# A change to a kernel

A Trainium2 kernel in Tile for eight cores. Each change is traced through the code before it is run; then its result is given, and at the end why.

## The inputs

From the reference program:

~~~python
kernel_name = 'mk_conv_preact_d2_conv_nhwc768_r2_c73782'
~~~

The reference program's inputs, by name, type and shape, before any split over the cores:

~~~text
x: bfloat16 [2, 48, 48, 384]
L0_conv_registers: bfloat16 [16, 384]
L0_conv_qkv_w: bfloat16 [1152, 384]
L0_conv_qkv_b: bfloat16 [1152]
L0_conv_out_w: bfloat16 [384, 384]
L0_conv_out_b: bfloat16 [384]
L1_conv_qkv_w: bfloat16 [1152, 384]
L1_conv_qkv_b: bfloat16 [1152]
L1_conv_proj_w: bfloat16 [384, 384]
L1_conv_proj_b: bfloat16 [384]
L1_conv_rel_pos_h: bfloat16 [63, 32]
L1_conv_rel_pos_w: bfloat16 [63, 32]
~~~

## The kernel

This version passes the check below. Parts that the changes do not touch are left out, as marked.

~~~python
import contextlib
import numpy as np
import ml_dtypes
from concourse import bass, mybir
BF = mybir.dt.bfloat16
F32 = mybir.dt.float32
I32 = mybir.dt.int32
ALU = mybir.AluOpType
AF = mybir.ActivationFunctionType
AX = mybir.AxisListType
C = 384
NH = 12
TOK = 576
NTOK = 2304
BR, BC = 4, 16
NBLK = 9
NK = 236
KT = 118
SCALE = float(1.0 / np.sqrt(32.0))
# ... lines 20 to 41 left out
        for bi, (qr, qc, kr, kc) in enumerate(_blocks()):
# ... lines 43 to 64 left out
HEADROOM = 70.0
TINY = 1e-35
LOST = 1e-30
PAIRS = [(0, 1), (2, 3), (4, 5), (6, 7), (8, 9), (10, 11)]
ALLC = [list(range(8))]
def kernel(tc, ins, outs):
    nc = tc.nc
    consts = {
        "onehot": nc.inline_tensor(_onehot_np(), name="c_onehot"),
        "mask": nc.inline_tensor(_mask_np(), name="c_mask"),
        "group": nc.inline_tensor(_group_np(), name="c_group"),
        "ident": nc.inline_tensor(_blockones_np(), name="c_ident"),
    }
    pid = nc.partition_id()
    with tc.sbuf_pool(name="flags", bufs=1) as fp:
# ... lines 80 to 82 left out
        with tc.If(flag > 0):
            _forward(tc, ins, outs, consts, pid, None, True)
def _forward(tc, ins, outs, consts, pid, bad, slow):
    nc = tc.nc
    blocks = _blocks()
# ... lines 88 to 93 stand in the diff
        r0 = l0.enter_context(tc.sbuf_pool(name="r0", bufs=3))
        ps0 = l0.enter_context(tc.tile_pool(name="ps0", bufs=2, space=bass.MemoryType.PSUM))
# ... lines 96 to 98 left out
        def ps_m():
            return pools["p"].tile([128, 512], F32, name="M", tag="M", bufs=4 if pools["p"] is ps0 else 1)
        idb = per.tile([128, 256], BF, name="idb")
        nc.sync.dma_start(out=idb[:], in_=consts["ident"][:, :])
# ... lines 103 to 108 stand in the diff
            return kaug[h][:].rearrange("p (t c) -> p t c", t=6)
        xin = stage(7)[0:96]
        w0raw, w1raw = [stage(11), stage(10)], [stage(9), stage(8)]
        xh0 = p0.tile([72, 2, C], BF, name="xh0")
        xh1 = p0.tile([72, 2, C], BF, name="xh1")
# ... lines 114 to 116 left out
        nc.sync.dma_start(
            out=xh0[:],
            in_=xf[bass.ds(((pid + 7) & 7) * TOK + 432, 144), :].rearrange("(t p) c -> p t c", p=72),
        )
        nc.sync.dma_start(
            out=xh1[:],
            in_=xf[bass.ds(((pid + 1) & 7) * TOK, 144), :].rearrange("(t p) c -> p t c", p=72),
# ... lines 124 to 133 stand in the diff
        nc.sync.dma_start(out=regs[:], in_=ins["L0_conv_registers"][:, :])
        braw = p0.tile([24, 128], BF, name="braw")
# ... lines 136 to 140 left out
        mask = p0.tile([KT, NBLK, 128], BF, name="mask")
        nc.sync.dma_start(
            out=mask[:], in_=consts["mask"][bass.ds((pid & 3) * KT, KT), :].rearrange("p (a b) -> p a b", a=NBLK)
        )
        rph = p0.tile([63, 2, 4, 32], BF, name="rph")
# ... lines 146 to 151 stand in the diff
        sxb = [
            sxa[:, 0:512].bitcast(BF),
# ... lines 154 to 156 left out
        for kt in range(3):
            cs = slice(kt * 128, kt * 128 + 128)
            for t in range(6):
                nc.tensor.transpose(sxb[kt][:, 144 + 96 * t : 240 + 96 * t], xin[:, t, cs], ident[:96, :96])
        for kt in range(3):
            cs = slice(kt * 128, kt * 128 + 128)
# ... lines 163 to 180 stand in the diff
            y = pool.tile(shape, F32, name="y" + tag)
            t = pool.tile(shape, F32, name="t" + tag)
            nc.vector.tensor_scalar(
                y[:].bitcast(I32), v[:].bitcast(I32), -0.5, 1597463007.0, ALU.mult, ALU.add
            )
            for _ in range(3):
                nc.vector.tensor_tensor(t[:], y[:], y[:], ALU.mult)
                nc.vector.tensor_tensor(t[:], t[:], v[:], ALU.mult)
# ... lines 189 to 194 stand in the diff
                tot[:], allst[:, bass.ds(pid & 4, 4), 0:6].rearrange("p r f -> p f r"), AX.X, ALU.add
            )
            g = ps_m()
            for kt in range(3):
                nc.tensor.matmul(
                    g[0:32, 0:2], gall[:, 32 * kt : 32 * kt + 32], tot[:, 2 * kt : 2 * kt + 2],
                    start=kt == 0, stop=kt == 2,
# ... lines 202 to 207 stand in the diff
                    start=True, stop=True,
# ... lines 209 to 226 stand in the diff
            )
            cc.wait_inc(cc.sems[0], inc, acquire=[st0[:]])
        for kt in range(3):
            nc.scalar.copy(xraw[:, kt, :], sxb[kt][:, 0:864])
        def load_wt(raw, dst, engs, kts=range(3)):
            for kt in kts:
                s = ps_s2()
                sb = s[:].bitcast(BF)
# ... lines 235 to 239 left out
        w0 = p0.tile([128, 3, 1536], BF, name="w0")
        load_wt(w0raw, w0, [nc.scalar.copy, nc.vector.tensor_copy, nc.scalar.copy])
        bias = per.tile([128, 24], F32, name="bias")
        bcol = per.tile([128, 24], BF, name="bcol")
        m = ps_m()
        mb = m[:].bitcast(BF)
# ... lines 246 to 282 stand in the diff
        def gather(dst, src, bi, eng):
            _, _, kr, kc = blocks[bi]
            for kt in range(3):
                s = src[:, kt, 0:864].rearrange("p (r c) -> p r c", c=48)[:, kr : kr + 10, kc : kc + 22]
                eng.tensor_copy(dst[:, kt, 0:220].rearrange("p (r c) -> p r c", c=22), s)
            eng.tensor_copy(dst[:, :, 220:236], src[:, :, 864:880])
        for hg in range(3):
# ... lines 290 to 313 left out
            nc.scalar.activation(
# ... lines 315 to 317 left out
                bias=bias[:, hg : hg + 1],
            )
# ... lines 320 to 327 stand in the diff
            prod[:],
            amx[:, 0, :].unsqueeze(2).to_broadcast([128, 3, 4]),
            gall[:, 480:484].unsqueeze(1).to_broadcast([128, 3, 4]),
            ALU.mult,
        )
# ... lines 333 to 349 stand in the diff
            return q[:, qr : qr + 4, qc : qc + 16]
        def l0_scores(bi, kblk):
            ps = []
            for jj in range(2):
                s = ps_s2()
                s3 = s[:].rearrange("p (a b) -> p a b", a=2)
                for hg in range(3):
                    for t in range(2):
                        for j2 in range(2):
                            j = 2 * jj + j2
                            nc.tensor.matmul(
                                s3[:KT, j2, (hg * 2 + t) * 64 : (hg * 2 + t + 1) * 64],
                                kblk[32 * j : 32 * j + 32, hg, t * KT : t * KT + KT],
                                q_of(j, hg, bi),
# ... lines 364 to 370 stand in the diff
                nc.vector.tensor_tensor(pv, pv, mk, ALU.mult)
                ps.append(p)
            return ps
        def l0_scores_slow(bi, kblk):
            m = ps_m()
            mb = m[:].bitcast(BF)
            for t in range(2):
                nc.tensor.transpose(mb[0:64, t * 128 : t * 128 + KT], mask[:, bi, t * 64 : t * 64 + 64], ident[:KT, :KT])
            neg = r0.tile([64, NK], F32, name="negs", bufs=1)
            nc.vector.tensor_scalar(
                neg[:].rearrange("p (t k) -> p t k", t=2),
# ... lines 382 to 388 stand in the diff
                    P = slice(32 * j, 32 * j + 32)
                    nc.vector.tensor_copy(qc[P, :].rearrange("p (r c) -> p r c", c=16), q_of(j, hg, bi))
                    m = ps_m()
                    nc.tensor.matmul(m[0:64, 0:NK], qc[P, :], kblk[32 * j : 32 * j + 32, hg, :], start=True, stop=True)
                    sm = r0.tile([64, NK], F32, name="sms", bufs=2)
# ... lines 394 to 405 left out
        def l0_v(vs, t, xblk):
            m = ps_m()
            for kt in range(3):
                nc.tensor.matmul(
                    m[:KT, 0:C],
                    xblk[:, kt, t * KT : t * KT + KT],
                    w0[:, kt, 768:1152],
# ... lines 413 to 433 stand in the diff
                rc[:n, :], ov[:, :, 32], TINY, 3e38, ALU.max, ALU.min, accum_out=min0[:n, ip : ip + 1]
            )
            nc.vector.reciprocal(rc[:n, :], rc[:n, :])
            on = r0.tile([128, C], BF, name="on0")
            nc.vector.tensor_tensor(
                on[:n, :].rearrange("p (h e) -> p h e", e=32),
                ov[:, :, 0:32],
                rc[:n, :].unsqueeze(2).to_broadcast([n, NH, 32]),
                ALU.mult,
            )
            return on
        def l0_out(bis, on):
            n = 64 * len(bis)
            m = ps_m()
            mb = m[:].bitcast(BF)
            for kt in range(3):
                nc.tensor.transpose(mb[:, kt * 128 : kt * 128 + n], on[:n, kt * 128 : kt * 128 + 128], ident[:n, :n])
            ot_ = r0.tile([128, 3, 128], BF, name="oT0")
            nc.vector.tensor_copy(ot_[:, :, 0:n], mb[:, 0:384].rearrange("p (a b) -> p a b", a=3)[:, :, 0:n])
            m = ps_m()
            for ot in range(3):
                for kt in range(3):
                    nc.tensor.matmul(
                        m[:, ot * 128 : ot * 128 + n],
# ... lines 458 to 488 stand in the diff
                nc.tensor.transpose(
                    mb[:, n * 64 : n * 64 + 63], rph[:, n, :, :].rearrange("p a b -> p (a b)"), ident[:63, :63]
                )
            mr = mb[:, 0:128].rearrange("p (a b) -> p a b", a=2)
            nc.vector.tensor_copy(rev[:, :, 0:63], mr[:, :, 0:63])
            for n in range(2):
                r = rev[:, n, 0:63]
                ap = bass.AP(r.tensor, r.offset + 62, [list(r.ap[0]), [-1, 63]])
                nc.vector.tensor_copy(ext[:, n, 32:95], ap)
# ... lines 498 to 513 stand in the diff
            for n in range(2):
                nc.tensor.matmul(m[:, 64 * n : 64 * n + 63], bones, rq[:, n, 0:63], start=True, stop=True)
            nc.vector.tensor_reduce(
                relb[:], m[:, 0:128].rearrange("p (a b) -> p a b", a=2)[:, :, 0:63], AX.X, ALU.max
            )
        def l1_consts_ab(j):
            P = slice(32 * j, 32 * j + 32)
# ... lines 521 to 523 left out
            def last(s, n, w):
                return bass.AP(s.tensor, s.offset + 47, [list(s.ap[0]), [1, n], [0, w]])
            eng = nc.gpsimd
            hs, ws = exh[P, :], ext[P, 1, :]
            eng.tensor_copy(ab[P, 0:12, 32 * j : 32 * j + 32], ident[P, P].unsqueeze(1).to_broadcast([32, 12, 32]))
            eng.tensor_tensor(ab[P, 0:12, a : a + 32], win(hs, 12, 0, 32), last(hs, 12, 32), ALU.subtract)
# ... lines 530 to 582 stand in the diff
        pools["p"] = st.enter_context(tc.tile_pool(name="pp", bufs=1, space=bass.MemoryType.PSUM))
        def ps_s():
            return pools["p"].tile([128, 1536], F32, name="S", tag="S", bufs=2)
        def ps_o():
            return pools["p"].tile([128, 512], F32, name="O", tag="O")
        rs, nb = group_norm(st1, p1, "1", 1e-5)
        xq = p1.tile([128, 3, TOK], BF, name="xq")
# ... lines 590 to 609 stand in the diff
            s = ps_s()
# ... lines 611 to 619 left out
            nc.scalar.activation(
                qT[:, hg, :].rearrange("p (a b) -> p a b", a=2), halves(s), AF.Identity,
                scale=SCALE, bias=bq[:, hg : hg + 1],
            )
        v1 = p1.tile([128, 18, 6, 96], BF, name="v1")
# ... lines 625 to 628 left out
        def q_norm():
            nc.vector.tensor_tensor(xq[:], qT[:], qT[:], ALU.mult)
            for hg in range(3):
                s = ps_s()
                for hh in range(2):
                    nc.tensor.matmul(
                        s[:, hh * 512 : hh * 512 + 288], bones, xq[:, hg, hh * 288 : hh * 288 + 288],
# ... lines 636 to 642 stand in the diff
            for b0 in range(0, w, 512):
                b1 = min(w, b0 + 512)
                for kt in range(3):
                    nc.tensor.matmul(
                        ps[:, b0:b1],
                        w1[:, kt, C + hg * 128 : C + hg * 128 + 128],
                        xkf[:, kt, c0 + b0 : c0 + b1],
                        start=kt == 0,
                        stop=kt == 2,
                    )
            if on_act:
                nc.scalar.activation(kst[:, hg, c0:c1], ps[:, 0:w], AF.Identity, bias=bias[:, 15 + hg : 16 + hg])
            else:
                nc.vector.tensor_scalar(kst[:, hg, c0:c1], ps[:, 0:w], bias[:, 15 + hg : 16 + hg], None, ALU.add)
        def k_norm(hg, i, c0, c1, ps):
            w = c1 - c0
            sq = r1.tile([128, 1536], BF, name="p1t", tag="p1t", bufs=4)
            nc.vector.tensor_tensor(sq[:, 0:w], kst[:, hg, c0:c1], kst[:, hg, c0:c1], ALU.mult)
            for b0 in range(0, w, 512):
                b1 = min(w, b0 + 512)
                nc.tensor.matmul(ps[:, b0:b1], bones, sq[:, b0:b1], start=True, stop=True)
            nc.vector.tensor_reduce(km[:, hg, i : i + 1], ps[:, 0:w], AX.X, ALU.max)
        def k_shift(hg, n):
            v = p1.tile([128, 3], F32, name=f"v2{hg}")
            nc.vector.tensor_reduce(v[:, 0:1], km[:, hg, 0:n], AX.X, ALU.max)
            nc.vector.tensor_scalar(v[:, 1:3], relb[:], 4.0, None, ALU.mult)
            nc.vector.tensor_scalar(v[:], v[:], 1e-30, None, ALU.max)
            y = rsqrt(v, p1, f"k{hg}", [128, 3])
            nc.vector.tensor_tensor(v[:], v[:], y[:], ALU.mult)
            nc.vector.tensor_reduce(y[:, 0:1], v[:], AX.X, ALU.add)
            nc.vector.tensor_scalar(y[:, 0:1], y[:, 0:1], -1.02, None, ALU.mult)
            nc.vector.tensor_scalar(crow[:, hg, :], qn[:, hg, :], y[:, 0:1], HEADROOM, ALU.mult, ALU.add)
        def k_dma(hg):
            for j in range(4):
                P = slice(32 * j, 32 * j + 32)
                nc.sync.dma_start(out=kaug[4 * hg + j][P, :], in_=kst[P, hg, :])
        def c_dma(hg):
# ... lines 680 to 697 stand in the diff
            o4 = [b.rearrange("p (k r c) -> p k r c", k=3, r=12) for b in banks]
            Ps = [slice(32 * j, 32 * j + 32) for j in range(4)]
            q4 = [
                qT[P, :, :].rearrange("p k (r c) -> p k r c", c=48)[:, :, :, 12 * cq : 12 * cq + 12] for P in Ps
# ... lines 702 to 707 left out
            for cl in range(12):
                qw = 12 * cq + cl
                for j in range(4):
                    nc.tensor.matmul(
                        o4[j][:, :, :, cl], ab[Ps[j], 12 + 47 - qw, :], q4[j][:, :, :, cl],
                        start=False, stop=cl == 11,
# ... lines 714 to 722 stand in the diff
        k_dma(0)
        q_norm()
        for i, (c0, c1) in enumerate(CH):
            k_norm(0, i, c0, c1, ps_s())
        k_shift(0, 2)
# ... lines 728 to 753 stand in the diff
            tiles = []
            for ip, (h0, h1) in enumerate(PAIRS):
                units = [(tt, h) for tt in range(18) for h in (h0, h1)]
                for u0 in range(0, len(units), per_tile):
                    tiles.append((ip, units[u0 : u0 + per_tile]))
            os_, ps = {}, {}
            def spot(i):
                return (i // per_bank) * 512 + (i % per_bank) * n
# ... lines 762 to 769 stand in the diff
                            s[:, spot(i) : spot(i) + n],
                            kaug[h][:, tt * 128 : tt * 128 + 128],
                            qaug[:, h, q0 : q0 + n],
# ... lines 773 to 777 left out
                    p = r1.tile([128, 1536], BF, name="p1t", tag="p1t", bufs=4)
                    nc.scalar.activation(
                        p[:].rearrange("p (a b) -> p a b", a=3)[:, 0:nb_, 0:w],
                        s[:].rearrange("p (a b) -> p a b", a=3)[:, 0:nb_, 0:w],
# ... lines 782 to 787 stand in the diff
                    if ip not in os_:
# ... lines 789 to 796 stand in the diff
                            vw(tt, h),
                            p[:, spot(i) : spot(i) + n],
                            start=tt == 0,
                            stop=tt == 17,
# ... lines 801 to 812 stand in the diff
                        slow_head(q0, t0, min(128, n - t0), h, hb, o)
                done(ip, o)
        def slow_head(q0, t0, w, h, hb, o):
            mx = r1.tile([128, 2], F32, name="mxl")
# ... lines 817 to 829 left out
            for i, (c0, c1) in enumerate(CH):
                e = r1.tile([128, 1536], BF, name="p1t", tag="p1t", bufs=4)
                nc.scalar.activation(e[:w, 0 : c1 - c0], ss[i][:w, 0 : c1 - c0], AF.Exp, bias=nm[:w, :])
                for u in range(0, (c1 - c0) // 128, 2):
# ... lines 834 to 841 left out
                    for v in range(2):
                        tt = c0 // 128 + u + v
                        nc.tensor.matmul(
                            o[hb : hb + 64, t0 : t0 + w], vw(tt, h), pt[:, v, 0:w], start=tt == 0, stop=tt == 17
# ... lines 846 to 868 stand in the diff
                m = ps_m()
                for kt in range(3):
                    nc.tensor.matmul(
                        m[:w, 0:C], oT[:, kt, t * 128 : t * 128 + w], w1[:, kt, 1152:1536], start=kt == 0, stop=False
# ... lines 873 to 890 left out
            with tc.collective(
                replica_groups=ALLC, shared_outs=[d for d, _ in parts] + [flall[:]] * last, sems=1
            ) as cc:
                inc = 0
                for d, src in parts:
                    inc += cc.remote_dma_broadcast_einops(
                        d, src, remote_sem=cc.sems[0],
                        repeat="R p k f -> S p R k f" if len(src.shape) == 3 else "R p f -> S p R f",
                    )
                if last:
                    inc += cc.remote_dma_broadcast_einops(
                        flall[:], flg[:], remote_sem=cc.sems[0], repeat="R p f -> S p (R f)"
                    )
                cc.wait_inc(cc.sems[0], inc, acquire=[d for d, _ in parts] + [flall[:]] * last)
# ... lines 905 to 917 left out
~~~

## The check

Each version is built for the chip and then run in the instruction-level simulator with its race detector on. The run must end, and the outputs must be finite and agree with the reference within bounds. A version can fail by a data race, a semaphore race, a deadlock, NaN or inf, wrong values, a read of memory that it has not written, or a refusal by the build. The simulator fills memory that was never written with NaN and refuses most reads of bytes that still belong to an earlier tile. Tile gives a tile its slot at its first write; tiles of one tag take their slots in the order in which the code first writes them, while other ready work may be reordered; a deadlock over slots is found when the kernel is built. The race detector takes semaphore waits and drains, with what follows from them, as order. Queue order serves between TensorE's matmuls and transposes, except in the row-tile case below; on another engine it does not order a compute instruction's write after an earlier compute instruction's read, whatever the distance. It also counts as data races, when nothing orders them, two engines on one PSUM bank and 32-partition quadrant, reads included; two matmuls from different row tiles of one tiling mode into one bank and quadrant; and two Pool instructions in which different Q7 cores both read or both write the same 16 partitions, the cores being counted from each operand's start partition. A wait on an engine's compute instruction covers its earlier compute instructions. Most reads of SBUF or PSUM bytes last written under another tensor's name are refused, padding included.

## Change 1, to the kernel above

~~~diff
--- before.py
+++ after.py
@@ -88,6 +88,8 @@
     xf = ins["x"][:, :, :, :].rearrange("b h w c -> (b h w) c")
     of = outs[0][:, :, :, :].rearrange("b h w c -> (b h w) c")
     with contextlib.ExitStack() as st:
+        E = mybir.EngineType
+        st.enter_context(tc.manual_schedule(engines={E.PE, E.Activation, E.DVE, E.Pool}))
         per = st.enter_context(tc.sbuf_pool(name="per", bufs=1))
         l0 = contextlib.ExitStack()
         p0 = l0.enter_context(tc.sbuf_pool(name="p0", bufs=1))
@@ -103,6 +105,7 @@
         ident = idb[:, 0:128]
         bones = idb[:, 128:256]
         every = per.tile([128, 8, 3, TOK], BF, name="every")
+        every_r = every[:]
         scr = every[:].rearrange("p a b c -> p (a b c)")
         kaug = [per.tile([128, NTOK], BF, name=f"kaug{h}") for h in range(NH)]
         def stage(h):
@@ -124,10 +127,11 @@
         )
         def load_raw(eng, qkv, out, raw):
             src = ins[qkv][:, :].rearrange("(t p) c -> p t c", p=128)
-            eng.dma_start(out=raw[0][:, 0:6, :], in_=src[:, 0:6, :])
+            eng.dma_start(out=raw[0][:, 0:3, :], in_=src[:, 0:3, :])
+            eng.dma_start(out=raw[0][:, 3:6, :], in_=src[:, 3:6, :])
             eng.dma_start(out=raw[1][:, 0:3, :], in_=src[:, 6:9, :])
             eng.dma_start(out=raw[1][:, 3:6, :], in_=ins[out][:, :].rearrange("(t p) c -> p t c", p=128))
-        load_raw(nc.scalar, "L0_conv_qkv_w", "L0_conv_out_w", w0raw)
+        load_raw(nc.sync, "L0_conv_qkv_w", "L0_conv_out_w", w0raw)
         gall = per.tile([128, 484], F32, name="gall")
         nc.sync.dma_start(out=gall[:], in_=consts["group"][:, :])
         regs = p0.tile([16, C], BF, name="regs")
@@ -146,6 +150,14 @@
         for n, k in enumerate(("L1_conv_rel_pos_h", "L1_conv_rel_pos_w")):
             for j in range(4):
                 nc.sync.dma_start(out=rph[:, n, j, :], in_=ins[k][:, :])
+        ab = per.tile([128, 60, 128], BF, name="ab")
+        ones = per.tile([1, 128], BF, name="ones")
+        onesf = p0.tile([128, 128], F32, name="onesf")
+        v0 = p0.tile([KT, 8, NH, 33], BF, name="v0")
+        nc.gpsimd.memset(ones[:], 1.0)
+        nc.gpsimd.memset(onesf[:], -1.01 * SCALE)
+        nc.gpsimd.memset(v0[:, :, :, 32:33], 1.0)
+        nc.gpsimd.memset(ab[:], 0.0)
         xraw = p0.tile([128, 3, 864], BF, name="xraw")
         sxa = ps_s2()
         sxc = ps_m()
@@ -163,18 +175,14 @@
             for t in range(2):
                 nc.tensor.transpose(sxb[kt][:, 72 * t : 72 * t + 72], xh0[:, t, cs], ident[:72, :72])
                 nc.tensor.transpose(sxb[kt][:, 720 + 72 * t : 792 + 72 * t], xh1[:, t, cs], ident[:72, :72])
-        def chan_stats(chunks, pool, tag, ncol):
-            n = len(chunks(0))
-            bs = pool.tile([128, 3, n, 6], F32, name="bs" + tag)
+        def pack_stats(bs, pool, tag, ncol):
             mv = pool.tile([128, 3, 2], F32, name="mv" + tag)
             pay = pool.tile([128, ncol], F32, name="pay" + tag)
             p3 = pay[:, 0:6].rearrange("p (a b) -> p a b", b=2)
             for kt in range(3):
-                for i, ap in enumerate(chunks(kt)):
-                    nc.vector.bn_stats(bs[:, kt, i, :], ap)
                 nc.vector.bn_aggr(mv[:, kt, :], bs[:, kt, :, :].rearrange("p a b -> p (a b)"))
+            nc.vector.tensor_tensor(p3[:, :, 1], mv[:, :, 0], mv[:, :, 0], ALU.mult)
             nc.vector.tensor_copy(p3[:, :, 0], mv[:, :, 0])
-            nc.vector.tensor_tensor(p3[:, :, 1], mv[:, :, 0], mv[:, :, 0], ALU.mult)
             nc.vector.tensor_tensor(p3[:, :, 1], p3[:, :, 1], mv[:, :, 1], ALU.add)
             return pay
         def rsqrt(v, pool, tag, shape):
@@ -189,6 +197,10 @@
                 nc.vector.tensor_scalar(t[:], t[:], -0.5, 1.5, ALU.mult, ALU.add)
                 nc.vector.tensor_tensor(y[:], y[:], t[:], ALU.mult)
             return y
+        eps_t = {}
+        for e in (1e-5, 1e-30):
+            eps_t[e] = per.tile([128, 1], F32, name=f"eps{len(eps_t)}")
+            nc.vector.memset(eps_t[e][:], e)
         def group_norm(allst, pool, tag, eps):
             tot = pool.tile([128, 6], F32, name="tot" + tag)
             nc.vector.tensor_reduce(
@@ -202,6 +214,13 @@
                 )
             g32 = pool.tile([32, 2], F32, name="g32" + tag)
             nc.vector.tensor_scalar(g32[:], g[0:32, 0:2], 0.25, None, ALU.mult)
+            m, e2 = g32[:, 0:1], g32[:, 1:2]
+            v = pool.tile([32, 2], F32, name="v" + tag)
+            nc.vector.scalar_tensor_tensor(v[:, 0:1], m, m, e2, ALU.mult, ALU.subtract)
+            nc.vector.tensor_scalar(v[:, 0:1], v[:, 0:1], 0.0, None, ALU.min)
+            nc.scalar.activation(v[:, 0:1], v[:, 0:1], AF.Sqrt, scale=-1.0, bias=eps_t[eps][0:32, :])
+            nc.vector.reciprocal(g32[:, 1:2], v[:, 0:1])
+            nc.vector.scalar_tensor_tensor(g32[:, 0:1], m, -1.0, g32[:, 1:2], ALU.mult, ALU.mult)
             for ot in range(3):
                 nc.tensor.matmul(
                     g[:, 8 + 2 * ot : 10 + 2 * ot], gall[0:32, 96 + 128 * ot : 224 + 128 * ot], g32[:],
@@ -209,18 +228,14 @@
                 )
             gs = pool.tile([128, 3, 2], F32, name="gs" + tag)
             nc.vector.tensor_copy(gs[:], g[:, 8:14].rearrange("p (a b) -> p a b", a=3))
-            m, e2 = gs[:, :, 0], gs[:, :, 1]
-            v = pool.tile([128, 3], F32, name="v" + tag)
-            nc.vector.tensor_tensor(v[:], m, m, ALU.mult)
-            nc.vector.tensor_tensor(v[:], e2, v[:], ALU.subtract)
-            nc.vector.tensor_scalar(v[:], v[:], 0.0, eps, ALU.max, ALU.add)
-            y = rsqrt(v, pool, tag, [128, 3])
-            nb = pool.tile([128, 3], F32, name="nb" + tag)
-            nc.vector.scalar_tensor_tensor(nb[:], m, -1.0, y[:], ALU.mult, ALU.mult)
-            return y, nb
+            return gs[:, :, 1], gs[:, :, 0]
         st0 = per.tile([128, 8, 6], F32, name="st0")
         st1 = per.tile([128, 8, 7], F32, name="st1")
-        pay0 = chan_stats(lambda kt: [sxb[kt][:, 144:432], sxb[kt][:, 432:720]], p0, "0", 6)
+        bs0 = p0.tile([128, 3, 2, 6], F32, name="bs0")
+        for kt in range(3):
+            for i in range(2):
+                nc.vector.bn_stats(bs0[:, kt, i, :], sxb[kt][:, 144 + 288 * i : 432 + 288 * i])
+        pay0 = pack_stats(bs0, p0, "0", 6)
         with tc.collective(replica_groups=ALLC, shared_outs=[st0[:]], sems=1) as cc:
             inc = cc.remote_dma_broadcast_einops(
                 st0[:], pay0[:], remote_sem=cc.sems[0], repeat="R p f -> S p R f"
@@ -246,37 +261,30 @@
         nc.tensor.transpose(mb[:, 0:24], braw[:], ident[:24, :24])
         nc.vector.tensor_copy(bias[:], mb[:, 0:24])
         nc.vector.tensor_copy(bcol[:], mb[:, 0:24])
-        m = ps_m()
-        for ot in range(3):
-            for kt in range(3):
-                nc.tensor.matmul(
-                    m[:, ot : ot + 1],
-                    w0[:, kt, 1152 + ot * 128 : 1280 + ot * 128],
-                    bcol[:, 6 + kt : 7 + kt],
-                    start=kt == 0,
-                    stop=kt == 2,
-                )
-        ob0 = p0.tile([128, 3], F32, name="ob0")
-        nc.vector.tensor_tensor(ob0[:], m[:, 0:3], bias[:, 9:12], ALU.add)
-        rs, nb = group_norm(st0, p0, "0", 1e-5)
         xn = p0.tile([128, 3, 880], BF, name="xn")
-        for kt in range(3):
-            nc.vector.tensor_scalar(
-                xn[:, kt, 0:864], xraw[:, kt, :], rs[:, kt : kt + 1], nb[:, kt : kt + 1], ALU.mult, ALU.add
-            )
         m = ps_m()
         mb = m[:].bitcast(BF)
         for kt in range(3):
             nc.tensor.transpose(mb[:, 16 * kt : 16 * kt + 16], regs[:, kt * 128 : kt * 128 + 128], ident[:16, :16])
         nc.vector.tensor_copy(xn[:, :, 864:880], mb[:, 0:48].rearrange("p (a b) -> p a b", a=3))
-        for r in w1raw:
-            nc.vector.tensor_copy(r[0:1, 0, 0:1], xn[0:1, 2, 0:1])
-        load_raw(nc.sync, "L1_conv_qkv_w", "L1_conv_proj_w", w1raw)
-        def load_onehot(h):
-            nc.vector.tensor_copy(kaug[h][0:1, 0:1], xn[0:1, 2, 0:1])
-            nc.sync.dma_start(out=kaug[h][:], in_=consts["onehot"][h % 4, :, :])
-        for h in (0, 1, 2, 3, 4, 5, 6, 7, 10, 11):
-            load_onehot(h)
+        def bias_row(w, bv, bo, name):
+            m = ps_m()
+            for kt in range(3):
+                nc.tensor.matmul(
+                    m[0:1, 0:C], bcol[:, bv + kt : bv + kt + 1], w[:, kt, 1152:1536], start=kt == 0, stop=False
+                )
+            for kt in range(3):
+                nc.tensor.matmul(
+                    m[0:1, kt * 128 : kt * 128 + 128], bcol[:, bo + kt : bo + kt + 1], ident[:], start=False, stop=kt == 2
+                )
+            row = per.tile([1, C], BF, name=name)
+            nc.vector.tensor_copy(row[:], m[0:1, 0:C])
+            return row
+        rs, nb = group_norm(st0, p0, "0", 1e-5)
+        for kt in range(3):
+            nc.vector.tensor_scalar(
+                xn[:, kt, 0:864], xraw[:, kt, :], rs[:, kt : kt + 1], nb[:, kt : kt + 1], ALU.mult, ALU.add
+            )
         kall = p0.tile([128, 3, 880], BF, name="kall")
         qall = p0.tile([128, 3, TOK], BF, name="qall")
         amx = p0.tile([128, 2, 3], F32, name="amx")
@@ -320,8 +328,6 @@
             nc.vector.tensor_reduce(
                 amx[:, 1, hg : hg + 1], qall[:, hg, :], AX.X, ALU.max, apply_absolute_value=True
             )
-        onesf = p0.tile([128, 128], F32, name="onesf")
-        nc.gpsimd.memset(onesf[:], 1.0)
         prod = p0.tile([128, 3, 4], F32, name="prod")
         nc.vector.tensor_tensor(amx[:, 0, :], amx[:, 0, :], amx[:, 1, :], ALU.mult)
         nc.vector.tensor_tensor(
@@ -333,17 +339,25 @@
         m = ps_m()
         nc.tensor.matmul(m[:, 0:12], onesf[:], prod[:].rearrange("p a b -> p (a b)"), start=True, stop=True)
         shift0 = p0.tile([128, 1], F32, name="shift0")
-        nc.vector.tensor_reduce(shift0[:], m[:, 0:12], AX.X, ALU.max)
-        nc.vector.tensor_scalar(shift0[:], shift0[:], -1.01 * SCALE, HEADROOM, ALU.mult, ALU.add)
-        nc.vector.tensor_scalar(shift0[:], shift0[:], 0.0, None, ALU.min)
+        nc.vector.tensor_reduce(shift0[:], m[:, 0:12], AX.X, ALU.min)
+        nc.vector.tensor_scalar(shift0[:], shift0[:], HEADROOM, None, ALU.add)
         min0 = per.tile([128, 5], F32, name="min0")
         nc.vector.memset(min0[:], 1.0)
-        v0 = p0.tile([KT, 8, NH, 33], BF, name="v0")
-        nc.gpsimd.memset(v0[:, :, :, 32:33], 1.0)
         x1 = per.tile([128, 3, TOK], BF, name="x1")
-        xb1 = p0.tile([128, 3, TOK], F32, name="xb1")
-        for kt in range(3):
-            nc.vector.tensor_scalar(xb1[:, kt, :], xraw[:, kt, 144:720], ob0[:, kt : kt + 1], None, ALU.add)
+        xsend = per.tile([128, 3, TOK], BF, name="xsend")
+        kblks = {}
+        def load_kblk(bi):
+            kblks[bi] = r0.tile([128, 3, NK], BF, name="kblk")
+            gather(kblks[bi], kall, bi, nc.vector)
+        load_kblk(0)
+        for r in w1raw:
+            nc.vector.tensor_copy(r[0:1, 0, 0:1], xn[0:1, 2, 0:1])
+        load_raw(nc.sync, "L1_conv_qkv_w", "L1_conv_proj_w", w1raw)
+        def load_onehot(h):
+            nc.vector.tensor_copy(kaug[h][0:1, 0:1], xn[0:1, 2, 0:1])
+            nc.sync.dma_start(out=kaug[h][:], in_=consts["onehot"][h % 4, :, :])
+        for h in (0, 1, 2, 3, 4, 5, 6, 7, 10, 11):
+            load_onehot(h)
         def q_of(j, hg, bi):
             qr, qc, _, _ = blocks[bi]
             q = qall[32 * j : 32 * j + 32, hg, :].rearrange("p (r c) -> p r c", c=48)
@@ -364,7 +378,7 @@
                                 start=True,
                                 stop=True,
                             )
-                p = r0.tile([KT, 2, 384], BF, name="p0t", tag="p0t", bufs=8)
+                p = r0.tile([KT, 2, 384], BF, name="p0t", tag="p0t", bufs=6)
                 nc.scalar.activation(p[:], s3[:KT, :, 0:384], AF.Exp, scale=SCALE, bias=shift0[:KT, :])
                 pv = p[:].rearrange("p a (h b) -> p (a h) b", b=128)
                 mk = mask[:, bi, :].unsqueeze(1).to_broadcast([KT, 6, 128])
@@ -382,7 +396,7 @@
                 mb[0:64, 0:256].rearrange("p (t k) -> p t k", t=2)[:, :, 0:KT],
                 1e30, -1e30, ALU.mult, ALU.add,
             )
-            ps = [r0.tile([KT, 2, 384], BF, name="p0t", tag="p0t", bufs=8) for _ in range(2)]
+            ps = [r0.tile([KT, 2, 384], BF, name="p0t", tag="p0t", bufs=6) for _ in range(2)]
             for hg in range(3):
                 for j in range(4):
                     qc = r0.tile([128, 64], BF, name="qcs", bufs=2)
@@ -413,21 +427,20 @@
                     start=kt == 0,
                     stop=kt == 2,
                 )
-            nc.scalar.copy(v0[:, 2 * vs + t, :, 0:32], m[:KT, 0:C].rearrange("p (h e) -> p h e", e=32))
-        def l0_pv(ip, bis, pss):
-            n = 64 * len(bis)
-            o = ps_m()
-            for b2, bi in enumerate(bis):
-                for h in range(NH):
-                    hg, j = h // 4, h % 4
-                    for t in range(2):
-                        nc.tensor.matmul(
-                            o[64 * b2 : 64 * b2 + 64, 33 * h : 33 * h + 33],
-                            pss[b2][j // 2][:, j % 2, (hg * 2 + t) * 64 : (hg * 2 + t + 1) * 64],
-                            v0[:, 2 * (bi % 4) + t, h, :],
-                            start=t == 0,
-                            stop=t == 1,
-                        )
+            eng = nc.vector.tensor_copy if t else nc.scalar.copy
+            eng(v0[:, 2 * vs + t, :, 0:32], m[:KT, 0:C].rearrange("p (h e) -> p h e", e=32))
+        def l0_pv(o, b2, bi, ps):
+            for h in range(NH):
+                hg, j = h // 4, h % 4
+                for t in range(2):
+                    nc.tensor.matmul(
+                        o[64 * b2 : 64 * b2 + 64, 33 * h : 33 * h + 33],
+                        ps[j // 2][:, j % 2, (hg * 2 + t) * 64 : (hg * 2 + t + 1) * 64],
+                        v0[:, 2 * (bi % 4) + t, h, :],
+                        start=t == 0,
+                        stop=t == 1,
+                    )
+        def l0_norm(o, ip, n):
             ov = o[:n, 0 : 33 * NH].rearrange("p (h e) -> p h e", e=33)
             rc = r0.tile([128, NH], F32, name="rc0")
             nc.vector.tensor_scalar(
@@ -458,31 +471,29 @@
                         w0[:, kt, 1152 + ot * 128 : 1280 + ot * 128],
                         ot_[:, kt, 0:n],
                         start=kt == 0,
-                        stop=kt == 2,
-                    )
+                        stop=False,
+                    )
+                nc.tensor.matmul(
+                    m[:, ot * 128 : ot * 128 + n], ob0[:, ot * 128 : ot * 128 + 128], ones[:, 0:n], start=False, stop=True
+                )
             for b2, bi in enumerate(bis):
                 qr, qc, _, _ = blocks[bi]
                 def blk(ap):
                     return ap.rearrange("p k (r c) -> p k r c", c=48)[:, :, qr : qr + 4, qc : qc + 16]
                 a = m[:, 0:384].rearrange("p (k n) -> p k n", k=3)[:, :, 64 * b2 : 64 * b2 + 64]
                 nc.vector.tensor_tensor(
-                    blk(x1[:]), a.rearrange("p k (r c) -> p k r c", c=16), blk(xb1[:]), ALU.add
+                    blk(x1[:]), a.rearrange("p k (r c) -> p k r c", c=16), blk(xraw[:, :, 144:720]), ALU.add
                 )
         w1 = per.tile([128, 3, 1536], BF, name="w1")
-        ob1 = per.tile([1, C], BF, name="ob1")
-        ones = per.tile([1, 128], BF, name="ones")
         ext = per.tile([128, 2, 96], BF, name="ext")
         rev = per.tile([128, 2, 64], BF, name="rev")
         exh = per.tile([128, 60], BF, name="exh")
-        ab = per.tile([128, 60, 128], BF, name="ab")
         relb = per.tile([128, 2], F32, name="relb")
         def l1_consts_a():
             load_wt(w1raw, w1, [nc.scalar.copy, nc.vector.tensor_copy, nc.scalar.copy])
             load_onehot(8)
             load_onehot(9)
         def l1_consts_t():
-            nc.gpsimd.memset(ones[:], 1.0)
-            nc.gpsimd.memset(ab[:], 0.0)
             m = ps_m()
             mb = m[:].bitcast(BF)
             for n in range(2):
@@ -498,16 +509,6 @@
                 nc.vector.tensor_copy(ext[:, n, 0:32], rev[:, n, 62:63].to_broadcast([128, 32]))
             nc.vector.tensor_copy(exh[:, 0:59], ext[:, 0, bass.ds(36 - (pid & 3) * 12, 59)])
         def l1_consts_b():
-            m = ps_m()
-            for kt in range(3):
-                nc.tensor.matmul(
-                    m[0:1, 0:C], bcol[:, 18 + kt : 19 + kt], w1[:, kt, 1152:1536], start=kt == 0, stop=False
-                )
-            for kt in range(3):
-                nc.tensor.matmul(
-                    m[0:1, kt * 128 : kt * 128 + 128], bcol[:, 21 + kt : 22 + kt], ident[:], start=False, stop=kt == 2
-                )
-            nc.vector.tensor_copy(ob1[:], m[0:1, 0:C])
             rq = p0.tile([128, 2, 64], BF, name="rq")
             nc.vector.tensor_tensor(rq[:, :, 0:63], rev[:, :, 0:63], rev[:, :, 0:63], ALU.mult)
             m = ps_m()
@@ -530,53 +531,67 @@
             eng.tensor_tensor(ab[P, 0:12, d + 2 : d + 17], win(hs, 12, 32, 15), last(hs, 12, 15), ALU.subtract)
             eng.tensor_tensor(ab[P, 12:60, b : b + 32], win(ws, 48, 0, 32), last(ws, 48, 32), ALU.subtract)
             eng.tensor_tensor(ab[P, 12:60, d + 17 : d + 32], win(ws, 48, 32, 15), last(ws, 48, 15), ALU.subtract)
-        pairs0 = [(0, 1), (2, 3), (4, 5), (6, 7), (8,)]
-        pss, ons = {}, {}
         xblks = [r0.tile([128, 3, NK], BF, name="xblk", tag="xblk", bufs=NBLK) for _ in range(NBLK)]
+        l1_consts_t()
         for bi in range(NBLK):
             gather(xblks[bi], xn, bi, nc.gpsimd)
-        l1_consts_t()
         for j in range(4):
             l1_consts_ab(j)
         with tc.collective(replica_groups=ALLC, shared_outs=[st1[:], every[:]], sems=4) as cc:
             incs = []
             def send_rows(i):
                 t = slice(192 * i, 192 * i + 192)
+                nc.vector.tensor_copy(xsend[:, i, :].rearrange("p (k t) -> p k t", k=3), x1[:, :, t])
                 incs.append(
                     cc.remote_dma_broadcast_einops(
-                        every[:, :, :, t], x1[:, :, t], remote_sem=cc.sems[i], repeat="R p k f -> S p R k f"
+                        every_r[:, :, i, :], xsend[:, i, :], remote_sem=cc.sems[i], repeat="R p f -> S p R f"
                     )
                 )
-            for step in range(len(pairs0) + 2):
-                if step < len(pairs0):
-                    bis = pairs0[step]
-                    pss[step] = []
-                    for bi in bis:
-                        kblk = r0.tile([128, 3, NK], BF, name="kblk")
-                        gather(kblk, kall, bi, nc.vector)
-                        pss[step].append((l0_scores_slow if slow else l0_scores)(bi, kblk))
-                        l0_v(bi % 4, 0, xblks[bi])
-                        l0_v(bi % 4, 1, xblks[bi])
-                if 1 <= step <= len(pairs0):
-                    ons[step - 1] = l0_pv(step - 1, pairs0[step - 1], pss[step - 1])
-                if step >= 2:
-                    l0_out(pairs0[step - 2], ons[step - 2])
-                if step == 1:
-                    l1_consts_a()
-                if step == 3:
+            bs1 = per.tile([128, 3, 3, 6], F32, name="bs1")
+            def stats_rows(i):
+                for kt in range(3):
+                    nc.vector.bn_stats(bs1[:, kt, i, :], x1[:, kt, 192 * i : 192 * i + 192])
+            pss, outs_ = {}, []
+            for bi in range(NBLK + 1):
+                if bi < NBLK:
+                    if bi + 1 < NBLK:
+                        load_kblk(bi + 1)
+                    pss[bi] = (l0_scores_slow if slow else l0_scores)(bi, kblks[bi])
+                    l0_v(bi % 4, 0, xblks[bi])
+                    l0_v(bi % 4, 1, xblks[bi])
+                if bi == 0:
+                    ob0 = bias_row(w0, 6, 9, "ob0")
+                if bi == 1:
                     l1_consts_b()
-                    send_rows(0)
-                if step == 4:
-                    send_rows(1)
-            pay1 = chan_stats(lambda kt: [x1[:, kt, 192 * i : 192 * i + 192] for i in range(3)], per, "1", 7)
+                if bi >= 1:
+                    b = bi - 1
+                    if b % 2 == 0:
+                        o = ps_m()
+                    l0_pv(o, b % 2, b, pss.pop(b))
+                    if outs_:
+                        l0_out(*outs_.pop())
+                        if b == 4:
+                            send_rows(0)
+                            stats_rows(0)
+                        if b == 6:
+                            send_rows(1)
+                            stats_rows(1)
+                    if b % 2 == 1 or b == NBLK - 1:
+                        bis = (b - 1, b) if b % 2 else (b,)
+                        outs_.append((bis, l0_norm(o, b // 2, 64 * len(bis))))
+            l0_out(*outs_.pop())
+            stats_rows(2)
+            pay1 = pack_stats(bs1, per, "1", 7)
             nc.vector.tensor_reduce(pay1[:, 6:7], min0[:], AX.X, ALU.min)
             inc1 = cc.remote_dma_broadcast_einops(
                 st1[:], pay1[:], remote_sem=cc.sems[3], repeat="R p f -> S p R f"
             )
             send_rows(2)
+            l1_consts_a()
+            ob1 = bias_row(w1, 18, 21, "ob1")
             cc.wait_inc(cc.sems[3], inc1, acquire=[st1[:]])
             for i in range(3):
-                cc.wait_inc(cc.sems[i], incs[i], acquire=[every[:, :, :, 192 * i : 192 * i + 192]])
+                cc.wait_inc(cc.sems[i], incs[i], acquire=[every_r[:, :, i, :]])
         l0.close()
         p1 = st.enter_context(tc.sbuf_pool(name="p1", bufs=1))
         r1 = st.enter_context(tc.sbuf_pool(name="r1", bufs=2))
@@ -590,20 +605,19 @@
         xk = p1.tile([128, 3, 4, TOK], BF, name="xk")
         bq = p1.tile([128, 3], F32, name="bq")
         nc.vector.tensor_scalar(bq[:], bias[:, 12:15], SCALE, None, ALU.mult)
+        ev = every[:].rearrange("p s b (k t) -> p s b k t", k=3)
         for kt in range(3):
             nc.scalar.activation(
                 xq[:, kt, :], x1[:, kt, :], AF.Identity, scale=rs[:, kt : kt + 1], bias=nb[:, kt : kt + 1]
             )
             nc.vector.tensor_scalar(
-                xk[:, kt, :, :], every[:, bass.ds(pid & 4, 4), kt, :], rs[:, kt : kt + 1], nb[:, kt : kt + 1],
-                ALU.mult, ALU.add,
+                xk[:, kt, :, :].rearrange("p s (b t) -> p s b t", b=3), ev[:, bass.ds(pid & 4, 4), :, kt, :],
+                rs[:, kt : kt + 1], nb[:, kt : kt + 1], ALU.mult, ALU.add,
             )
         xkf = xk[:].rearrange("p k r t -> p k (r t)")
         kst = scr[:, 0:6912].rearrange("p (k t) -> p k t", k=3)
         qT = p1.tile([128, 3, TOK], BF, name="qT")
         qn = p1.tile([128, 3, TOK], BF, name="qn")
-        tiny = p1.tile([128, 1], F32, name="tiny")
-        nc.vector.memset(tiny[:], 1e-30)
         def halves(s):
             return s[:].rearrange("p (a b) -> p a b", a=3)[:, 0:2, 0:288]
         for hg in range(3):
@@ -636,7 +650,7 @@
                         start=True, stop=True,
                     )
                 nc.scalar.activation(
-                    qn[:, hg, :].rearrange("p (a b) -> p a b", a=2), halves(s), AF.Sqrt, bias=tiny[:]
+                    qn[:, hg, :].rearrange("p (a b) -> p a b", a=2), halves(s), AF.Sqrt, bias=eps_t[1e-30][:]
                 )
         def k_chunk(hg, c0, c1, ps, on_act):
             w = c1 - c0
@@ -680,18 +694,21 @@
             for j in range(4):
                 d = 32 * ((j + 3) % 4)
                 nc.sync.dma_start(out=qaug[d : d + 1, 4 * hg + j, :], in_=crow[32 * j : 32 * j + 1, hg, :])
-        def v_tile(tt):
-            m = ps_m()
-            for kt in range(3):
-                nc.tensor.matmul(
-                    m[:, 0:C],
-                    xkf[:, kt, tt * 128 : tt * 128 + 128],
-                    w1[:, kt, 768:1152],
-                    start=kt == 0,
-                    stop=kt == 2,
-                )
-            vd = v1[:, tt, :, :].rearrange("p a (b e) -> p a b e", e=32)[:, :, 0:3:2, :]
-            nc.vector.tensor_copy(vd, m[:, 0:C].rearrange("p (a b e) -> p a b e", a=6, b=2))
+        def v_group(hg, t0, n, ps, evac):
+            for i in range(n):
+                tt = t0 + i
+                for kt in range(3):
+                    nc.tensor.matmul(
+                        ps[:, i * 128 : i * 128 + 128],
+                        xkf[:, kt, tt * 128 : tt * 128 + 128],
+                        w1[:, kt, 768 + hg * 128 : 896 + hg * 128],
+                        start=kt == 0,
+                        stop=kt == 2,
+                    )
+            pv = ps[:, 0 : n * 128].rearrange("p (t b e) -> p t b e", b=4, e=32)
+            for pr in range(2):
+                vd = v1[:, t0 : t0 + n, 2 * hg + pr, :].rearrange("p t (b e) -> p t b e", e=32)[:, :, 0:3:2, :]
+                evac(vd, pv[:, :, 2 * pr : 2 * pr + 2, :])
         def rel_quarter(cq):
             s, m = ps_s(), ps_m()
             banks = [s[:, 0:432], s[:, 512:944], s[:, 1024:1456], m[:, 0:432]]
@@ -714,9 +731,8 @@
                     )
             qa = qaug[:].rearrange("p (k j) (r c) -> p k j r c", j=4, c=48)
             for j in range(4):
-                for k in range(3):
-                    eng = nc.scalar.copy if j % 2 else nc.vector.tensor_copy
-                    eng(qa[:, k, j, :, 12 * cq : 12 * cq + 12], o4[j][:, k, :, :])
+                eng = nc.scalar.copy if j % 2 else nc.vector.tensor_copy
+                eng(qa[:, :, j, :, 12 * cq : 12 * cq + 12], o4[j])
         CH = ((0, 1536), (1536, 2304))
         for c0, c1 in CH:
             k_chunk(0, c0, c1, ps_s(), c0 == 0)
@@ -728,26 +744,37 @@
         for cq in range(4):
             rel_quarter(cq)
         c_dma(0)
-        def k_back(hg):
-            for i in range(5):
-                c0, c1 = 512 * i, min(NTOK, 512 * i + 512)
-                k_chunk(hg, c0, c1, ps_m(), False)
-            k_dma(hg)
-            for i in range(5):
-                c0, c1 = 512 * i, min(NTOK, 512 * i + 512)
-                k_norm(hg, i, c0, c1, ps_m())
-            k_shift(hg, 5)
-            c_dma(hg)
+        v_group(0, 0, 12, ps_s(), nc.vector.tensor_copy)
+        v_group(0, 12, 6, ps_s(), nc.scalar.copy)
+        def background(hg):
+            spans = [(i, 512 * i, min(NTOK, 512 * i + 512)) for i in range(5)]
+            jobs = [lambda c0=c0, c1=c1: k_chunk(hg, c0, c1, ps_m(), False) for _, c0, c1 in spans]
+            def first_norm():
+                k_dma(hg)
+                k_norm(hg, 0, 0, 512, ps_m())
+            jobs.append(first_norm)
+            jobs += [lambda i=i, c0=c0, c1=c1: k_norm(hg, i, c0, c1, ps_m()) for i, c0, c1 in spans[1:]]
+            def shift():
+                k_shift(hg, 5)
+                c_dma(hg)
+            jobs.append(shift)
+            jobs += [
+                lambda t0=t0: v_group(hg, t0, min(4, 18 - t0), ps_m(), nc.vector.tensor_copy) for t0 in range(0, 18, 4)
+            ]
+            return jobs
+        todo = background(1) + background(2)
         def vw(tt, h):
             return v1[:, tt, h // 2, 32 * (h % 2) : 32 * (h % 2) + 64]
         min1 = p1.tile([128, 24], F32, name="min1")
         nc.vector.memset(min1[:], 1.0)
+        rc = p1.tile([128, 448], F32, name="rc")
+        nc.vector.memset(rc[:], 1.0)
         flg = p1.tile([128, 1], F32, name="flg")
         flall = p1.tile([128, 8], F32, name="flall")
         col = [0]
         yA = scr[:, 0 : 8 * 4 * C].rearrange("p (r t c) -> p r t c", r=8, t=4)
         yB = xk[:].rearrange("p k r t -> p (k r t)")[:, 0 : 8 * C].rearrange("p (r t c) -> p r t c", r=8, t=1)
-        def heads_fast(q0, n, done, before):
+        def heads_fast(q0, n, done):
             LAG = 2
             per_bank = 512 // n
             per_tile = 3 * per_bank
@@ -762,8 +789,6 @@
             for it in range(len(tiles) + LAG):
                 if it < len(tiles):
                     ip, us = tiles[it]
-                    if it == 0 or tiles[it - 1][0] != ip:
-                        before(ip)
                     s = ps_s()
                     for i, (tt, h) in enumerate(us):
                         nc.tensor.matmul(
@@ -782,6 +807,9 @@
                         AF.Exp,
                     )
                     ps[it] = p
+                    since = it - [x[0] for x in tiles].index(ip)
+                    if todo and (ip == 0 or since < LAG or since >= LAG + 4):
+                        todo.pop(0)()
                 if it >= LAG:
                     ip, us = tiles[it - LAG]
                     h0, h1 = PAIRS[ip]
@@ -789,8 +817,6 @@
                         os_[ip] = ps_o()
                     o, p = os_[ip], ps.pop(it - LAG)
                     for i, (tt, h) in enumerate(us):
-                        if ip == 0 and h == h0 and q0 == 0:
-                            v_tile(tt)
                         hb = 0 if h == h0 else 64
                         nc.tensor.matmul(
                             o[hb : hb + 64, 0:n],
@@ -801,12 +827,10 @@
                         )
                     if us[-1] == (17, h1):
                         done(ip, o)
-        def heads_slow(q0, n, done, before):
-            if q0 == 0:
-                for tt in range(18):
-                    v_tile(tt)
+        def heads_slow(q0, n, done):
+            while todo:
+                todo.pop(0)()
             for ip, (h0, h1) in enumerate(PAIRS):
-                before(ip)
                 o = ps_o()
                 for h, hb in ((h0, 0), (h1, 64)):
                     for t0 in range(0, n, 128):
@@ -846,23 +870,23 @@
                         )
         def attend(q0, n, yall):
             oT = r1.tile([128, 3, 448], BF, name="oT1", bufs=1)
-            def before(ip):
-                if q0 == 0 and ip in (1, 3):
-                    k_back((ip + 1) // 2)
             def done(ip, o):
-                for h, ob, sb in ((PAIRS[ip][0], 0, 32), (PAIRS[ip][1], 96, 64)):
-                    rc = r1.tile([128, 448], F32, name="rc1", bufs=1)
+                hs = ((PAIRS[ip][0], 0, 32), (PAIRS[ip][1], 96, 64))
+                for h, ob, sb in hs:
                     nc.vector.tensor_scalar(
                         rc[ob : ob + 32, 0:n], o[sb : sb + 32, 0:n], TINY, 3e38, ALU.max, ALU.min,
                         accum_out=min1[ob : ob + 32, col[0] : col[0] + 1],
                     )
                     col[0] += 1
-                    nc.vector.reciprocal(rc[ob : ob + 32, 0:n], rc[ob : ob + 32, 0:n])
+                osb = r1.tile([128, 448], F32, name="osb", bufs=1)
+                nc.vector.tensor_copy(osb[:, 0:n], o[:, 0:n])
+                nc.vector.reciprocal(rc[:, 0:n], rc[:, 0:n])
+                for h, ob, _ in hs:
                     j = h % 4
                     nc.vector.tensor_tensor(
-                        oT[32 * j : 32 * j + 32, h // 4, 0:n], o[ob : ob + 32, 0:n], rc[ob : ob + 32, 0:n], ALU.mult
-                    )
-            (heads_slow if slow else heads_fast)(q0, n, done, before)
+                        oT[32 * j : 32 * j + 32, h // 4, 0:n], osb[ob : ob + 32, 0:n], rc[ob : ob + 32, 0:n], ALU.mult
+                    )
+            (heads_slow if slow else heads_fast)(q0, n, done)
             y = r1.tile([128, 4, C], BF, name="y1", bufs=1)
             tts = [(t, min(128, n - t * 128)) for t in range((n + 127) // 128)]
             for t, w in tts:
~~~

### Trace

1. Hunks, in order.
 - `manual_schedule` is entered for PE, Activation, DVE and Pool.
 - `every_r` names `every`.
 - `load_raw` splits its first DMA; the L0 load moves from scalar to sync.
 - `ab`, `ones`, `onesf`, `v0` and their Pool memsets move to the front; `onesf` becomes -1.01*SCALE.
 - `chan_stats` becomes `pack_stats`; `bs0` and `bs1` move out of it.
 - `group_norm` takes its rsqrt on 32 groups with `eps_t`.
 - `ob0` becomes a bf16 row from `bias_row`; `xb1` goes.
 - `load_kblk` prefetches; one-hot loads come later; `p0t` drops from 8 to 6 buffers.
 - `l0_pv` splits from `l0_norm`; `l0_out` adds the bias by a K=1 matmul.
 - `l1_consts_t` goes before the gathers; its memsets are gone.
 - `xsend`, `send_rows`, `stats_rows` and the block loop are rewritten; `every` is read through `ev`.
 - `v_tile` becomes `v_group`; `k_back` becomes `todo` jobs; `rel_quarter` copies three k at once.
 - `rc` is shared and preset; `osb` is new.

2. Group norm. `tot` feeds `g[0:32,0:2]`, then `g32` holds m and e2. `v = m*m - e2`, min 0, Sqrt with scale -1 and bias eps gives sqrt(var+eps). The reciprocal overwrites e2 after its last read, then column 0 becomes -m*rs. The second matmul spreads both over channels: `gs[:, :, 1]` is the scale and `gs[:, :, 0]` the bias, the order returned. `eps_t[eps][0:32, :]` is memset beforehand. Values hold.

3. Shift. `onesf` at -1.01*SCALE makes each sum negative, so max becomes `ALU.min`, plus HEADROOM. The old clamp `min(...,0.0)` is gone; could the shift be positive? At most 70, when the bound is zero. The exponent is then at most 70 by the same bound, and exp(70) is about 2.5e30, finite in bf16. Closed.

4. Block loop by hand. bi=0: scores 0, `ob0`. bi=1: b=0, `o` allocated, rows 0:64. bi=2: b=1, rows 64:128, norm of (0,1). b=2: new `o`, `l0_out` of (0,1). b=4: (2,3) out, so blocks 0..3 are in `x1`, enough for tokens 0:192 if blocks run by rows (`_blocks` is left out). b=6: blocks 0..5, rows 1. b=8: (6,7) out, norm of (8,) with n=64, then the last `l0_out` and `stats_rows(2)`. All rows are written before they are sent.

5. Slots. `p0t`: two per block, two blocks live, so 4 of 6. `kblk`: at most 2 to 3 of 3. Does `o`, held over an iteration, block PE among 4 M slots? Slots come from a free pool, so three stay for `l0_v`, `l0_out` and the slow scores. Every release precedes its reuse in program order on all four engines.

6. Bias row. `bcol` against w0 columns 1152:1536 starts the bank, then identity matmuls add onto columns already written. In `l0_out` the K=1 matmul uses start=False after three kt matmuls into the same columns, so it adds. `ones` is written at the front, `ob0` at bi=0, the first read at bi=3. Good.

7. Sends. `xsend[:, i, :]` is [128,576] and lands in `every_r[:, :, i, :]`, [128,8,576]. `ev[:, 4 ranks, :, kt, :]` is [128,4,3,192] and matches `xk` as (b t). Each third has its own semaphore and acquire. `w1` is loaded before `ob1` reads it.

8. Attention jobs. n=448 gives per_tile 3, 36 units, 12 tiles a pair. Each background has 5+1+4+1+5 = 16 jobs. Pair 0 pops 12, pair 1 pops 8 (since 0,1,6..11): 20, so hg 1 is ready before pair 2. Pairs 2 and 3 finish all 32 before pair 4. `p1t`: three exp tiles live plus one `sq` is 4 of 4, and the previous `sq` has been freed. `v_group(0)` precedes the loop; 12 tiles fill 1536 columns, each matmul inside one bank. `vd` picks 0:32 and 64:96, as `vw` expects.

9. `done`: `o` is full on 128 rows, and `rc` rows 32..95 hold 1.0 from the memset, with reciprocal 1.0. The final multiply has `osb` and `rc` both starting at `ob`: one quadrant. Good.

10. Space in the second half, visible tiles: per about 120300 bytes, p1 about 61000 counting `qaug` there, r1 about 20500, together about 201800 of about 212800. Some tiles are left out, so the sum is not complete; nothing printed exceeds.

11. Pool order. Previously the Pool code ran: gathers of nine `xblks`, then in `l1_consts_t` `nc.gpsimd.memset(ab[:], 0.0)`, then `l1_consts_ab(j)`. The `ab` writes had to wait for that memset, since they overlap its bytes, and such a wait covers earlier Pool instructions, the gathers included if they were issued before it. Now the memset stands at the front, before the gathers. What orders `gather(xblks[8], xn, 8, nc.gpsimd)` with `l1_consts_ab(1)`?

12. The gather's operands start at partition 0, so cores 2 and 3 read `xn` and write `xblk` on partitions 32..63. `ab[P, 0:12, 32 * j : 32 * j + 32]` with j=1 starts at 32, so counted from there cores 0 and 1 read `ident` and write `ab` on partitions 32..63. Different Q7 cores touch the same 16 partitions, and the check counts that even for two reads. The Trainium skill's GPSIMD page says that consecutive Pool instructions are no barrier between cores, so queue order does not serve.

13. Does another wait close it? The `ab` bytes need only the early memset. `ident` comes by DMA. `exh` and `ext` come from DVE in `l1_consts_t`, which is issued before the gathers and depends on none of them. `l1_consts_ab(0)` adds no reader of `xblk`. The first consumer of `xblk` is PE in `l0_v`, and Pool does not wait on it there. `xblk` and `ab` share no bytes. No printed line orders the pair; lines 521 to 523 inside `l1_consts_ab` are left out and may only set offsets.

14. Weighing: values, slots and collectives trace clean. The suspect is the removed memset wait between gathers on all 128 partitions and quadrant-started Pool writes. If the detector goes by partitions, as stated, it meets that pair in the first half, ahead of anything later. What remains uncertain is whether the builder inserts some Pool wait that no printed line shows. The forecast is a data race.

Verdict before the run: it fails with a data race (chance of passing: 36 in 100).

### Result

The version deadlocked.

~~~text
concourse.bass_interp.DeadlockException: Deadlock detected!
Tile v0_296 (needed by I-297, InstTensorScalarPtr from kernel.py::219) is waiting for a slot of tag 'v0' (without tag= or offset=, a tile's tag is its name) of pool 'p0' (bufs=1); all of that tag's slots are held by v0_166.
If the tiles on a line above must be live at the same time, raise bufs= for their tag or give some of them another tag.
Core 0, ins I-298, InstTensorScalarPtr from kernel.py::220 deadlocked waiting for instruction I-297, InstTensorScalarPtr from kernel.py::219 to complete in instruction I-298
Core 0, ins I-299, InstActivation from kernel.py::221 deadlocked waiting for instruction I-298, InstTensorScalarPtr from kernel.py::220 to complete in instruction I-299
Core 0, ins I-300, InstReciprocal from kernel.py::222 deadlocked waiting for instruction I-297, InstTensorScalarPtr from kernel.py::219 to complete in instruction I-300
Core 0, ins I-300, InstReciprocal from kernel.py::222 deadlocked waiting for instruction I-299, InstActivation from kernel.py::221 to complete in instruction I-300
Core 0, ins I-300, InstReciprocal from kernel.py::222 deadlocked waiting for instruction I-298, InstTensorScalarPtr from kernel.py::220 to start in instruction I-300
Core 0, ins I-301, InstTensorScalarPtr from kernel.py::223 deadlocked waiting for instruction I-300, InstReciprocal from kernel.py::222 to complete in instruction I-301
Core 0, ins I-301, InstTensorScalarPtr from kernel.py::223 deadlocked waiting for instruction I-297, InstTensorScalarPtr from kernel.py::219 to complete in instruction I-301
Core 0, ins I-302, InstMatmult from kernel.py::225 deadlocked waiting for instruction I-300, InstReciprocal from kernel.py::222 to complete in instruction I-302
Core 0, ins I-302, InstMatmult from kernel.py::225 deadlocked waiting for instruction I-301, InstTensorScalarPtr from kernel.py::223 to complete in instruction I-302
Core 0, ins I-303, InstMatmult from kernels/tile_own_96f2d638
~~~

## Trying a fix

The message says that `v0_296` waits for the one slot of tag `v0` in pool `p0`, held by `v0_166`. Line 219 writes the first: `group_norm` names its [32, 2] tile `"v" + tag`, with tag "0". The second is the [KT, 8, NH, 33] tile also named `v0`. The change moved that tile's memset ahead of `group_norm`. Its last readers are the matmuls of `l0_pv`, whose inputs need `xn`, which needs `rs, nb`: a cycle. Lines 220 to 225 only follow from it; the text is cut at I-303. Formerly the small tile was written and freed first. A repair can supply separate tags while the early memset stays. Renaming inside `group_norm` also parts the second call's tile from `v1` in `p1`, the same slip there, harmless in its present order.

~~~diff
--- before.py
+++ after.py
@@ -216,5 +216,5 @@
             nc.vector.tensor_scalar(g32[:], g[0:32, 0:2], 0.25, None, ALU.mult)
             m, e2 = g32[:, 0:1], g32[:, 1:2]
-            v = pool.tile([32, 2], F32, name="v" + tag)
+            v = pool.tile([32, 2], F32, name="gvar" + tag)
             nc.vector.scalar_tensor_tensor(v[:, 0:1], m, m, e2, ALU.mult, ALU.subtract)
             nc.vector.tensor_scalar(v[:, 0:1], v[:, 0:1], 0.0, None, ALU.min)
~~~

The tags `gvar0` and `gvar1` meet no printed name, so the statistics no longer wait for the value tile. Each adds 8 bytes a partition before padding, little against the trace's total. The main risk was hidden by the deadlock: steps 11 to 13 find no wait between the Pool gathers and `l1_consts_ab(1)`, whose cores differ on partitions 32 to 63. That possible data race makes the outcome about even. Chance of passing: 50 in 100.

The patched version passed the check.

The pass confirms that the shared tag caused the deadlock, though the patched version was not run on a chip. It cures the fault, adds no order and gives up no part of the change, only one small slot in `p0` and one in `p1`. The "possible data race" of the forecast was not reported. For `v1` in `p1`, where the order was already safe, the run proves no need of the new name.

## Why change 1 failed

The deciding rules stand in the message and in the check's text: without `tag=` or `offset=` a tile's tag is its name, and a tile takes its slot at its first write. Before the change `group_norm` finished with its small tile before the large tile's memset, so one slot served both in turn. Moving that memset to the front reversed the two first writes.

On a chip. The build stops while the instructions are being ordered, so no program exists and nothing reaches a chip.

The trace in hindsight. Step 5 went wrong. It ended "Every release precedes its reuse in program order on all four engines" after counting only `p0t`, `kblk` and the M tiles. Step 1 noted that `v0` moved to the front, and step 2 checked the arithmetic of `group_norm`, but neither expanded `name="v" + tag` for the call `group_norm(st0, p0, "0", 1e-5)`. The strings and `bufs=1` were all printed.

Steps 12 to 14 forecast a race between the Pool gathers and `l1_consts_ab`. The patched version has the same Pool lines, and the check reported nothing there, so the forecast of a reported race was wrong. Step 13's "No printed line orders the pair" speaks of printed lines only; neither they nor the runs show why the detector is silent. Step 14's "values, slots and collectives trace clean" repeats the error of step 5 for the slots. Step 8's counts hold: 16 jobs per background, 12 plus 8 pops in the first two pairs.

To carry over. When a change moves a tile's first write earlier, expand every computed tag in its pool (the name, where neither `tag=` nor `offset=` is given), such as `"v" + tag`. Look for tiles of the same tag whose first writes now fall inside the moved tile's lifetime, and count whether more of them are live at once than the tag has `bufs`; here one was enough, since `p0` has `bufs=1`.
